# A change to a kernel

A Trainium2 kernel in Tile. Each change is traced through the code before it is run; then its result is given, and at the end why.

## The reference

~~~python
import numpy as np
import jax
import jax.numpy as jnp
def _softmax(x, axis=-1):
    return jax.nn.softmax(x, axis=axis)
def _gelu(x):
    return jax.nn.gelu(x, approximate=True)
def _silu(x):
    return jax.nn.silu(x)
def _sigmoid(x):
    return jax.nn.sigmoid(x)
def _layernorm(x, axis=-1, eps=1e-05):
    m = jnp.mean(x, axis=axis, keepdims=True)
    v = jnp.var(x, axis=axis, keepdims=True)
    return (x - m) / jnp.sqrt(v + eps)
def _scatter_add(tgt, idx, src, axis=0):
    return tgt.at[idx].add(src)
def _segment_sum(src, seg, n):
    return jax.ops.segment_sum(src, seg, n)
kernel_name = 'mk_cond_resid_d1_seqx_r4_8c6c49'
def setup_inputs(seed: int=0):
    np.random.seed(seed)
    _w = jnp.asarray
    def _rec_inputs():
        import jax
        import jax.numpy as jnp
        _rk = jax.random.key(seed)
        x = -0.0002928 + 1 * jax.random.normal(jax.random.fold_in(_rk, 1), (64, 64, 256), jnp.float32)
        _lenS = 64 - jax.random.randint(jax.random.fold_in(_rk, 7), (64,), 0, max(1, 64 // 4) + 1, jnp.int32)
        _lenS2 = 64 - jax.random.randint(jax.random.fold_in(_rk, 8), (64,), 0, max(1, 64 // 4) + 1, jnp.int32)
        cond_256 = -0.106481 + 1.03144 * jax.random.normal(jax.random.fold_in(_rk, 11), (64, 64), jnp.float32)
        return (x, cond_256)
    x, cond_256 = _rec_inputs()
    def _L0_cond_setup():
        import jax, jax.numpy as jnp
        import numpy as np
        TOP_K = 2
        EPS = 1e-06
        B, S, H, G, E, M = (2, 512, 256, 64, 8, 512)
        key = jax.random.key(seed)
        ks = jax.random.split(key, 16)
        s_h = 1.0 / np.sqrt(H)
        s_g = 1.0 / np.sqrt(G)
        s_m = 1.0 / np.sqrt(M)
        return {'x': jax.random.normal(ks[0], (B, S, H), jnp.float32), 'genre_embed': jax.random.normal(ks[1], (B, 1, G), jnp.float32), 'rms_w': jnp.ones((H,), jnp.float32), 'wg_W': jax.random.normal(ks[2], (H, E), jnp.float32) * s_h, 'wg_b': jnp.zeros((E,), jnp.float32), 'gg_W': jax.random.normal(ks[3], (G, E), jnp.float32) * s_g, 'gg_b': jnp.zeros((E,), jnp.float32), 'W1': jax.random.normal(ks[4], (E, H, M), jnp.float32) * s_h, 'b1': jnp.zeros((E, M), jnp.float32), 'W2': jax.random.normal(ks[5], (E, M, M), jnp.float32) * s_m, 'b2': jnp.zeros((E, M), jnp.float32), 'W3': jax.random.normal(ks[6], (E, M, H), jnp.float32) * s_m, 'b3': jnp.zeros((E, H), jnp.float32)}
    _L0_cond_all = _L0_cond_setup()
    _L0_cond_in = {k: v for k, v in _L0_cond_all.items() if k in ('rms_w', 'wg_W', 'wg_b', 'gg_W', 'gg_b', 'W1', 'b1', 'W2', 'b2', 'W3', 'b3')}
    del _L0_cond_all
    return {'x': x, 'cond_256': cond_256, 'L0_cond_rms_w': _L0_cond_in['rms_w'], 'L0_cond_wg_W': _L0_cond_in['wg_W'], 'L0_cond_wg_b': _L0_cond_in['wg_b'], 'L0_cond_gg_W': _L0_cond_in['gg_W'], 'L0_cond_gg_b': _L0_cond_in['gg_b'], 'L0_cond_W1': _L0_cond_in['W1'], 'L0_cond_b1': _L0_cond_in['b1'], 'L0_cond_W2': _L0_cond_in['W2'], 'L0_cond_b2': _L0_cond_in['b2'], 'L0_cond_W3': _L0_cond_in['W3'], 'L0_cond_b3': _L0_cond_in['b3']}
def reference(x, cond_256, L0_cond_rms_w, L0_cond_wg_W, L0_cond_wg_b, L0_cond_gg_W, L0_cond_gg_b, L0_cond_W1, L0_cond_b1, L0_cond_W2, L0_cond_b2, L0_cond_W3, L0_cond_b3):
    import jax
    import jax.numpy as jnp
    def _L0_cond_ref(x, genre_embed, rms_w, wg_W, wg_b, gg_W, gg_b, W1, b1, W2, b2, W3, b3):
        import jax, jax.numpy as jnp
        import numpy as np
        TOP_K = 2
        EPS = 1e-06
        E = W1.shape[0]
        var = jnp.mean(x * x, axis=-1, keepdims=True)
        xn = rms_w * (x * jax.lax.rsqrt(var + EPS))
        gate = xn @ wg_W + wg_b + (genre_embed @ gg_W + gg_b)
        gate_w = jax.nn.softmax(gate, axis=-1)
        topk_w, topk_i = jax.lax.top_k(gate_w, TOP_K)
        cw = jnp.sum(jax.nn.one_hot(topk_i, E, dtype=x.dtype) * topk_w[..., None], axis=-2)
        h1 = jax.nn.relu(jnp.einsum('bsh,ehm->bsem', x, W1) + b1)
        h2 = jax.nn.relu(jnp.einsum('bsem,emn->bsen', h1, W2) + b2)
        out_e = jnp.einsum('bsen,enh->bseh', h2, W3) + b3
        return jnp.einsum('bseh,bse->bsh', out_e, cw)
    x = x + _L0_cond_ref(x, cond_256[:, None, :], L0_cond_rms_w, L0_cond_wg_W, L0_cond_wg_b, L0_cond_gg_W, L0_cond_gg_b, L0_cond_W1, L0_cond_b1, L0_cond_W2, L0_cond_b2, L0_cond_W3, L0_cond_b3)
    return x
_drawn_inputs = setup_inputs
def setup_inputs(seed=0):
    import zlib
    import numpy as np
    out = dict(_drawn_inputs(seed))
    spreads = {'L0_cond_rms_w': (1.0, 0.2),
     'L0_cond_wg_b': (0.0, 0.1),
     'L0_cond_gg_b': (0.0, 0.1),
     'L0_cond_b1': (0.0, 0.32),
     'L0_cond_b2': (0.0, 0.1),
     'L0_cond_b3': (0.0, 0.1)}
    factors = {}
    for name, (base, spread) in spreads.items():
        noise = np.random.default_rng([zlib.crc32(name.encode()), seed]).standard_normal(out[name].shape)
        drawn = base * np.exp(spread * noise) if base else spread * noise
        out[name] = jnp.asarray(drawn.astype(out[name].dtype))
    for name, factor in factors.items():
        out[name] = (out[name] * factor).astype(out[name].dtype)
    return out
~~~

## The kernel

This version passes the check below.

~~~python
from contextlib import ExitStack
import concourse.bass as bass
import concourse.tile as tile
from concourse import mybir
from concourse.bass import ts
from concourse.masks import make_identity
from concourse._compat import with_exitstack
F32 = mybir.dt.float32
AF = mybir.ActivationFunctionType
ALU = mybir.AluOpType
AX = mybir.AxisListType
EPS = 1e-6
BIG = 3.0e38
@with_exitstack
def kernel_body(
    ctx: ExitStack,
    tc: tile.TileContext,
    x: bass.AP,
    cond: bass.AP,
    rms_w: bass.AP,
    wg_W: bass.AP,
    wg_b: bass.AP,
    gg_W: bass.AP,
    gg_b: bass.AP,
    W1: bass.AP,
    b1: bass.AP,
    W2: bass.AP,
    b2: bass.AP,
    W3: bass.AP,
    b3: bass.AP,
    out: bass.AP,
):
    nc = tc.nc
    P = 128
    B, S, H = x.shape
    G = cond.shape[1]
    E, _, M = W1.shape
    NT = B * S
    NI = NT // P
    TPB = 4
    NB = NI // TPB
    TB = TPB * P
    HC = H // P
    MC = M // P
    REP = P // B
    xr = x.rearrange("b s h -> (b s) h").rearrange("(p i) h -> p i h", p=P)
    outr = out.rearrange("b s h -> (b s) h").rearrange("(p i) h -> p i h", p=P)
    const = ctx.enter_context(tc.tile_pool(name="const", bufs=1))
    work = ctx.enter_context(tc.tile_pool(name="work", bufs=2))
    wpool = ctx.enter_context(tc.tile_pool(name="weights", bufs=2))
    hpool = ctx.enter_context(tc.tile_pool(name="hidden", bufs=3))
    ps_h = ctx.enter_context(tc.tile_pool(name="ps_h", bufs=4, space=bass.MemoryType.PSUM))
    ps_o = ctx.enter_context(tc.tile_pool(name="ps_o", bufs=2, space=bass.MemoryType.PSUM))
    ps_g = ctx.enter_context(tc.tile_pool(name="ps_g", bufs=1, space=bass.MemoryType.PSUM))
    ps_s = ctx.enter_context(tc.tile_pool(name="ps_s", bufs=1, space=bass.MemoryType.PSUM))
    vecs = const.tile([E * MC * 2 + HC, P], F32, name="vecs")
    nc.scalar.dma_start(vecs[0 : E * MC, :], b1.rearrange("e (c p) -> (e c) p", p=P))
    nc.scalar.dma_start(vecs[E * MC : 2 * E * MC, :], b2.rearrange("e (c p) -> (e c) p", p=P))
    nc.scalar.dma_start(vecs[2 * E * MC : 2 * E * MC + HC, :], rms_w.rearrange("(c p) -> c p", p=P))
    wg_sb = const.tile([P, HC, E], F32, name="wg_sb")
    nc.scalar.dma_start(wg_sb, wg_W.rearrange("(c p) e -> p c e", p=P))
    cond_sb = const.tile([B, G], F32, name="cond_sb")
    nc.scalar.dma_start(cond_sb, cond)
    gg_sb = const.tile([G + 2, E], F32, name="gg_sb")
    nc.scalar.dma_start(gg_sb[0:G, :], gg_W)
    nc.scalar.dma_start(gg_sb[G : G + 1, :], gg_b.unsqueeze(0))
    nc.scalar.dma_start(gg_sb[G + 1 : G + 2, :], wg_b.unsqueeze(0))
    b3_sb = const.tile([E, H], F32, name="b3_sb")
    nc.scalar.dma_start(b3_sb, b3)
    acc = []
    for j in range(NB):
        xt = const.tile([P, TPB, H], F32, tag=f"x{j}", name=f"x{j}")
        nc.sync.dma_start(xt, xr[:, ts(j, TPB), :])
        acc.append(xt)
    def load_weights(e):
        w1 = wpool.tile([P, HC, M], F32, tag="w1", name=f"w1_{e}")
        nc.sync.dma_start(w1, W1[e].rearrange("(c p) m -> p c m", p=P))
        w2 = wpool.tile([P, MC, M], F32, tag="w2", name=f"w2_{e}")
        nc.sync.dma_start(w2, W2[e].rearrange("(c p) n -> p c n", p=P))
        w3 = wpool.tile([P, MC, H], F32, tag="w3", name=f"w3_{e}")
        nc.sync.dma_start(w3, W3[e].rearrange("(c p) h -> p c h", p=P))
        return w1, w2, w3
    weights = {0: load_weights(0), 1: load_weights(1)}
    ident = const.tile([P, P], F32, name="ident")
    make_identity(nc, ident)
    rank = const.tile([P, E], F32, name="rank")
    for e in range(E):
        nc.gpsimd.memset(rank[:, e : e + 1], float(E - e))
    nv = 2 * E * MC + HC
    vps = ps_s.tile([P, nv], F32, tag="small", name="vps")
    nc.tensor.transpose(vps, vecs, ident[:nv, :nv])
    vT = const.tile([P, nv], F32, name="vT")
    nc.vector.tensor_copy(vT, vps)
    for c in range(HC):
        k = 2 * E * MC + c
        nc.vector.tensor_scalar(wg_sb[:, c, :], wg_sb[:, c, :], vT[:, k : k + 1], None, ALU.mult)
    cps = ps_s.tile([G, B], F32, tag="small", name="cps")
    nc.tensor.transpose(cps, cond_sb, ident[:B, :B])
    condT = const.tile([G + 2, B, REP], F32, name="condT")
    nc.vector.memset(condT[G : G + 2, :, :], 1.0)
    for r in range(REP):
        nc.vector.tensor_copy(condT[0:G, :, r], cps)
    gps = ps_s.tile([P, E], F32, tag="small", name="gps")
    nc.tensor.matmul(
        gps, lhsT=condT.rearrange("g b r -> g (b r)"), rhs=gg_sb, start=True, stop=True
    )
    ggate = const.tile([P, E], F32, name="ggate")
    nc.vector.tensor_copy(ggate, gps)
    xT = []
    ss = const.tile([P, NI], F32, name="ss")
    gate_ps = ps_g.tile([P, NI, E], F32, name="gate_ps")
    for j in range(NB):
        xTj = const.tile([P, HC, TB], F32, tag=f"xT{j}", name=f"xT{j}")
        for c in range(HC):
            tp = ps_h.tile([P, TB], F32, tag="ph", name=f"tp{j}_{c}")
            for k in range(TPB):
                nc.tensor.transpose(tp[:, ts(k, P)], acc[j][:, k, ts(c, P)], ident)
            nc.vector.tensor_copy(xTj[:, c, :], tp)
        for k in range(TPB):
            i = j * TPB + k
            sq = work.tile([P, H], F32, tag="sq", name=f"sq{i}")
            nc.scalar.activation(sq, acc[j][:, k, :], AF.Square, accum_out=ss[:, i : i + 1])
            for c in range(HC):
                nc.tensor.matmul(
                    gate_ps[:, i, :],
                    lhsT=xTj[:, c, ts(k, P)],
                    rhs=wg_sb[:, c, :],
                    start=(c == 0),
                    stop=(c == HC - 1),
                )
        xT.append(xTj)
    cw = const.tile([P, NI, E], F32, name="cw")
    def routing():
        def t2(name):
            return const.tile([P, NI], F32, name=name)
        def t3(name):
            return const.tile([P, NI, E], F32, name=name)
        def over_e(t):
            return t.unsqueeze(2).to_broadcast([P, NI, E])
        def over_i(t):
            return t.unsqueeze(1).to_broadcast([P, NI, E])
        var = t2("var")
        nc.vector.tensor_scalar(var, ss, 1.0 / H, EPS, ALU.mult, ALU.add)
        root = t2("root")
        nc.scalar.activation(root, var, AF.Sqrt)
        y = t2("y")
        nc.vector.reciprocal(y, root)
        t = t2("t")
        nc.vector.tensor_tensor(t, var, y, ALU.mult)
        nc.vector.tensor_tensor(t, t, y, ALU.mult)
        nc.vector.tensor_scalar(t, t, -0.5, 1.5, ALU.mult, ALU.add)
        rstd = t2("rstd")
        nc.vector.tensor_tensor(rstd, y, t, ALU.mult)
        gate = t3("gate")
        nc.vector.tensor_tensor(gate, gate_ps, over_e(rstd), ALU.mult)
        nc.vector.tensor_tensor(gate, gate, over_i(ggate), ALU.add)
        m1 = t2("m1")
        nc.vector.tensor_reduce(m1, gate, AX.X, ALU.max)
        w = t3("w")
        nc.vector.tensor_tensor(w, gate, over_e(m1), ALU.subtract)
        nc.scalar.activation(w, w, AF.Exp)
        den = t2("den")
        nc.vector.tensor_reduce(den, w, AX.X, ALU.add)
        nc.vector.reciprocal(den, den)
        nc.vector.tensor_tensor(w, w, over_e(den), ALU.mult)
        def pick(g, m, name):
            sc = t3(f"sc{name}")
            nc.vector.tensor_tensor(sc, g, over_e(m), ALU.is_equal)
            nc.vector.tensor_tensor(sc, sc, over_i(rank), ALU.mult)
            top = t2(f"top{name}")
            nc.vector.tensor_reduce(top, sc, AX.X, ALU.max)
            nc.vector.tensor_tensor(sc, sc, over_e(top), ALU.is_equal)
            return sc
        oh1 = pick(gate, m1, "1")
        nc.vector.scalar_tensor_tensor(gate, oh1, -BIG, gate, ALU.mult, ALU.add)
        m2 = t2("m2")
        nc.vector.tensor_reduce(m2, gate, AX.X, ALU.max)
        oh2 = pick(gate, m2, "2")
        nc.vector.tensor_tensor(oh1, oh1, oh2, ALU.add)
        nc.vector.tensor_tensor(cw, w, oh1, ALU.mult)
    routing()
    def layer1(e, j):
        h1 = hpool.tile([P, MC, TB], F32, tag="h1", name=f"h1_{e}_{j}")
        for m in range(MC):
            ph = ps_h.tile([P, TB], F32, tag="ph", name=f"p1_{e}_{j}_{m}")
            for c in range(HC):
                nc.tensor.matmul(
                    ph,
                    lhsT=weights[e][0][:, c, ts(m, P)],
                    rhs=xT[j][:, c, :],
                    start=(c == 0),
                    stop=(c == HC - 1),
                )
            k = e * MC + m
            nc.scalar.activation(h1[:, m, :], ph, AF.Relu, bias=vT[:, k : k + 1])
        return h1
    def layer2(e, j, h1):
        h2 = hpool.tile([P, MC, TB], F32, tag="h2", name=f"h2_{e}_{j}")
        for n in range(MC):
            ph = ps_h.tile([P, TB], F32, tag="ph", name=f"p2_{e}_{j}_{n}")
            for m in range(MC):
                nc.tensor.matmul(
                    ph,
                    lhsT=weights[e][1][:, m, ts(n, P)],
                    rhs=h1[:, m, :],
                    start=(m == 0),
                    stop=(m == MC - 1),
                )
            k = E * MC + e * MC + n
            nc.scalar.activation(h2[:, n, :], ph, AF.Relu, bias=vT[:, k : k + 1])
        return h2
    def layer3(e, j, h2):
        for k in range(TPB):
            i = j * TPB + k
            po = ps_o.tile([P, H], F32, tag="po", name=f"po_{e}_{j}_{k}")
            for n in range(MC):
                nc.tensor.matmul(
                    po,
                    lhsT=h2[:, n, ts(k, P)],
                    rhs=weights[e][2][:, n, :],
                    start=(n == 0),
                    stop=(n == MC - 1),
                )
            a = acc[j][:, k, :]
            nc.vector.scalar_tensor_tensor(a, po, cw[:, i, e : e + 1], a, ALU.mult, ALU.add)
    def add_b3(j):
        tp = ps_s.tile([E, TB], F32, tag="small", name=f"cwp{j}")
        for k in range(TPB):
            nc.tensor.transpose(tp[:, ts(k, P)], cw[:, j * TPB + k, :], ident)
        cwT = work.tile([E, TB], F32, tag="cwT", name=f"cwT{j}")
        nc.vector.tensor_copy(cwT, tp)
        for k in range(TPB):
            po = ps_o.tile([P, H], F32, tag="po", name=f"pb_{j}_{k}")
            nc.tensor.matmul(po, lhsT=cwT[:, ts(k, P)], rhs=b3_sb, start=True, stop=True)
            a = acc[j][:, k, :]
            nc.vector.tensor_tensor(a, po, a, ALU.add)
    steps = [(e, j) for e in range(E) for j in range(NB)]
    h1s, h2s = {}, {}
    for s in range(len(steps) + 2):
        if s < len(steps):
            h1s[s] = layer1(*steps[s])
        if 1 <= s <= len(steps):
            h2s[s - 1] = layer2(*steps[s - 1], h1s.pop(s - 1))
        if s >= 2:
            e, j = steps[s - 2]
            if e == 0:
                add_b3(j)
            layer3(e, j, h2s.pop(s - 2))
            if j == NB - 1 and e + 2 < E:
                weights[e + 2] = load_weights(e + 2)
            if e == E - 1:
                nc.sync.dma_start(outr[:, ts(j, TPB), :], acc[j])
_INS = [
    "x", "cond_256", "L0_cond_rms_w", "L0_cond_wg_W", "L0_cond_wg_b", "L0_cond_gg_W", "L0_cond_gg_b",
    "L0_cond_W1", "L0_cond_b1", "L0_cond_W2", "L0_cond_b2", "L0_cond_W3", "L0_cond_b3",
]
_OUTS = [((64, 64, 256), "float32")]
def kernel(**inputs):
    import numpy as _np
    import concourse.bacc as _bacc
    import concourse.tile as _tile
    from concourse import mybir as _mybir
    from concourse.bass_utils import run_bass_kernel_spmd as _run
    nc = _bacc.Bacc("TRN2", target_bir_lowering=False, num_devices=1)
    arrays, args = {}, []
    for name in _INS:
        a = _np.ascontiguousarray(inputs[name])
        arrays[f"in_{name}_dram"] = a
        args.append(nc.dram_tensor(f"in_{name}_dram", a.shape, _mybir.dt.from_np(a.dtype), kind="ExternalInput").ap())
    for i, (shape, dtype) in enumerate(_OUTS):
        dt = _mybir.dt.from_np(_np.dtype(dtype))
        args.append(nc.dram_tensor(f"out_{i}_dram", shape, dt, kind="ExternalOutput").ap())
    with _tile.TileContext(nc) as tc:
        kernel_body(tc, *args)
    r = _run(nc, [arrays], core_ids=[0])
    got = tuple(r.results[0][f"out_{i}_dram"] for i in range(len(_OUTS)))
    return got[0]
~~~

## The check

Each version is built for the chip and then run in the instruction-level simulator with its race detector on. The run must end, and the outputs must be finite and agree with the reference within bounds. A version can fail by a data race, a semaphore race, a deadlock, NaN or inf, wrong values, a read of memory that it has not written, or a refusal by the build. The simulator fills memory that was never written with NaN and refuses most reads of bytes that still belong to an earlier tile. Tile gives a tile its slot at its first write; tiles of one tag take their slots in the order in which the code first writes them, while other ready work may be reordered; a deadlock over slots is found when the kernel is built.

## Change 1, to the kernel above

~~~diff
--- before.py
+++ after.py
@@ -6,6 +6,8 @@
 from concourse.masks import make_identity
 from concourse._compat import with_exitstack
 F32 = mybir.dt.float32
+F16 = mybir.dt.float16
+I32 = mybir.dt.int32
 AF = mybir.ActivationFunctionType
 ALU = mybir.AluOpType
 AX = mybir.AxisListType
@@ -31,6 +33,7 @@
     out: bass.AP,
 ):
     nc = tc.nc
+    V = nc.vector
     P = 128
     B, S, H = x.shape
     G = cond.shape[1]
@@ -38,218 +41,568 @@
     NT = B * S
     NI = NT // P
     TPB = 4
-    NB = NI // TPB
-    TB = TPB * P
+    NG = NI // TPB
     HC = H // P
     MC = M // P
     REP = P // B
-    xr = x.rearrange("b s h -> (b s) h").rearrange("(p i) h -> p i h", p=P)
-    outr = out.rearrange("b s h -> (b s) h").rearrange("(p i) h -> p i h", p=P)
+    TOPK = 2
+    NA = 8
+    GA = NA // TPB
+    NB = NI - NA
+    BT = 128
+    NPAIR = NT * TOPK
+    NREST = (NPAIR - TOPK * BT + E * (BT - 1)) // BT
+    NSURE = (NPAIR - E * BT) // BT
+    GC = 16
+    NCH = TOPK * NI // GC
+    xrows = x.rearrange("b s h -> (b s) h")
+    orows = out.rearrange("b s h -> (b s) h")
+    xr = xrows.rearrange("(p i) h -> p i h", p=P)
+    our = orows.rearrange("(p i) h -> p i h", p=P)
+    cwdA = tc.dram_tile([NT, E], F32, name="cwdA")
+    cwdR = tc.dram_tile([NT, E], F32, name="cwdR")
     const = ctx.enter_context(tc.tile_pool(name="const", bufs=1))
-    work = ctx.enter_context(tc.tile_pool(name="work", bufs=2))
-    wpool = ctx.enter_context(tc.tile_pool(name="weights", bufs=2))
-    hpool = ctx.enter_context(tc.tile_pool(name="hidden", bufs=3))
-    ps_h = ctx.enter_context(tc.tile_pool(name="ps_h", bufs=4, space=bass.MemoryType.PSUM))
-    ps_o = ctx.enter_context(tc.tile_pool(name="ps_o", bufs=2, space=bass.MemoryType.PSUM))
-    ps_g = ctx.enter_context(tc.tile_pool(name="ps_g", bufs=1, space=bass.MemoryType.PSUM))
-    ps_s = ctx.enter_context(tc.tile_pool(name="ps_s", bufs=1, space=bass.MemoryType.PSUM))
-    vecs = const.tile([E * MC * 2 + HC, P], F32, name="vecs")
-    nc.scalar.dma_start(vecs[0 : E * MC, :], b1.rearrange("e (c p) -> (e c) p", p=P))
-    nc.scalar.dma_start(vecs[E * MC : 2 * E * MC, :], b2.rearrange("e (c p) -> (e c) p", p=P))
-    nc.scalar.dma_start(vecs[2 * E * MC : 2 * E * MC + HC, :], rms_w.rearrange("(c p) -> c p", p=P))
-    wg_sb = const.tile([P, HC, E], F32, name="wg_sb")
-    nc.scalar.dma_start(wg_sb, wg_W.rearrange("(c p) e -> p c e", p=P))
+    wall = ctx.enter_context(tc.tile_pool(name="wall", bufs=1))
+    psum = ctx.enter_context(tc.tile_pool(name="psum", bufs=1, space=bass.MemoryType.PSUM))
+    PB = [psum.tile([P, 512], F32, tag=f"pb{k}", name=f"pb{k}") for k in range(8)]
+    def buf(pool, shape, name, dt=F32):
+        return pool.tile(shape, dt, tag=name, name=name)
+    rings = {}
+    def ring(pool, shape, tag, bufs, b, dt=F32):
+        if tag not in rings:
+            rings[tag] = [buf(pool, shape, f"{tag}_{k}", dt) for k in range(bufs)]
+        return rings[tag][b % bufs]
+    rwT = const.tile([P, HC], F32, name="rwT")
+    nc.scalar.dma_start(rwT, rms_w.rearrange("(c p) -> p c", p=P))
+    wg_in = const.tile([P, HC, E], F32, name="wg_in")
+    nc.scalar.dma_start(wg_in, wg_W.rearrange("(c p) e -> p c e", p=P))
     cond_sb = const.tile([B, G], F32, name="cond_sb")
     nc.scalar.dma_start(cond_sb, cond)
     gg_sb = const.tile([G + 2, E], F32, name="gg_sb")
     nc.scalar.dma_start(gg_sb[0:G, :], gg_W)
     nc.scalar.dma_start(gg_sb[G : G + 1, :], gg_b.unsqueeze(0))
     nc.scalar.dma_start(gg_sb[G + 1 : G + 2, :], wg_b.unsqueeze(0))
-    b3_sb = const.tile([E, H], F32, name="b3_sb")
-    nc.scalar.dma_start(b3_sb, b3)
-    acc = []
-    for j in range(NB):
-        xt = const.tile([P, TPB, H], F32, tag=f"x{j}", name=f"x{j}")
-        nc.sync.dma_start(xt, xr[:, ts(j, TPB), :])
-        acc.append(xt)
-    def load_weights(e):
-        w1 = wpool.tile([P, HC, M], F32, tag="w1", name=f"w1_{e}")
-        nc.sync.dma_start(w1, W1[e].rearrange("(c p) m -> p c m", p=P))
-        w2 = wpool.tile([P, MC, M], F32, tag="w2", name=f"w2_{e}")
-        nc.sync.dma_start(w2, W2[e].rearrange("(c p) n -> p c n", p=P))
-        w3 = wpool.tile([P, MC, H], F32, tag="w3", name=f"w3_{e}")
-        nc.sync.dma_start(w3, W3[e].rearrange("(c p) h -> p c h", p=P))
-        return w1, w2, w3
-    weights = {0: load_weights(0), 1: load_weights(1)}
+    vecs = const.tile([2 * E * MC, P], F32, name="vecs")
+    nc.scalar.dma_start(vecs[0 : E * MC, :], b1.rearrange("e (c p) -> (e c) p", p=P))
+    nc.scalar.dma_start(vecs[E * MC : 2 * E * MC, :], b2.rearrange("e (c p) -> (e c) p", p=P))
+    b3_sb = const.tile([P, E, H], F32, name="b3_sb")
+    w1a = wall.tile([P, E, HC, M], F32, name="w1a")
+    w2a = wall.tile([P, E, MC, M], F32, name="w2a")
+    w3a = wall.tile([P, E, MC, H], F32, name="w3a")
+    big = wall.tile([P, NG - GA, TPB, H], F32, name="big")
+    bigf = big.rearrange("p j k h -> p (j k h)")
+    hid = wall.tile([P, 4, MC, BT], F32, name="hid")
     ident = const.tile([P, P], F32, name="ident")
     make_identity(nc, ident)
+    ones = const.tile([P, P], F32, name="ones")
+    nc.gpsimd.memset(ones, 1.0)
     rank = const.tile([P, E], F32, name="rank")
-    for e in range(E):
-        nc.gpsimd.memset(rank[:, e : e + 1], float(E - e))
-    nv = 2 * E * MC + HC
-    vps = ps_s.tile([P, nv], F32, tag="small", name="vps")
-    nc.tensor.transpose(vps, vecs, ident[:nv, :nv])
-    vT = const.tile([P, nv], F32, name="vT")
-    nc.vector.tensor_copy(vT, vps)
+    nc.gpsimd.iota(rank, [[-1, E]], base=E, channel_multiplier=0, allow_small_or_imprecise_dtypes=True)
+    tri = const.tile([P, P], F32, name="tri")
+    nc.gpsimd.affine_select(
+        out=tri, in_=ones, pattern=[[1, P]], compare_op=ALU.is_gt, fill=0.0, base=0, channel_multiplier=-1
+    )
+    seg = const.tile([P, E, NB], F32, name="seg")
+    nc.gpsimd.memset(seg, 1.0)
+    nc.gpsimd.memset(seg[:, :, 0:1], 0.0)
+    segA = const.tile([P, E, NA], F32, name="segA")
+    nc.gpsimd.memset(segA, 1.0)
+    nc.gpsimd.memset(segA[:, :, 0:1], 0.0)
+    iotx = const.tile([P, P, GC], F16, name="iotx")
+    nc.gpsimd.iota(iotx, [[1, P], [0, GC]], base=0, channel_multiplier=0, allow_small_or_imprecise_dtypes=True)
+    iot = const.tile([P, NREST], F32, name="iot")
+    nc.gpsimd.iota(iot, [[1, NREST]], base=0, channel_multiplier=0, allow_small_or_imprecise_dtypes=True)
+    tokc = const.tile([P, NI], F32, name="tokc")
+    nc.gpsimd.iota(tokc, [[1, NI]], base=-NT // 2, channel_multiplier=NI, allow_small_or_imprecise_dtypes=True)
+    tokv = const.tile([P, NI], F32, name="tokv")
+    tok16 = const.tile([P, NI], F16, name="tok16")
+    idxA = const.tile([P, E], I32, name="idxA")
+    idxR = const.tile([P, NREST], I32, name="idxR")
+    ebt = const.tile([P, NREST], I32, name="ebt")
+    nex = const.tile([P, 1], I32, name="nex")
+    vT = const.tile([P, 2, E, MC], F32, name="vT")
+    xin = [big[:, j % (NG - GA)] for j in range(NG)]
+    def load_x(j):
+        nc.sync.dma_start(xin[j], xr[:, ts(j, TPB), :])
+    for j in range(NG - GA):
+        load_x(j)
+    gx = ctx.enter_context(tc.tile_pool(name="gx", bufs=1))
+    def t2(name, n, dt=F32):
+        return buf(gx, [P, n], name, dt)
+    def t3(name, n):
+        return buf(gx, [P, n, E], name)
+    def te(name, dt=F32):
+        return buf(gx, [P, E], name, dt)
+    cw8B = t3("cw8B", NI)
+    nc.gpsimd.memset(cw8B, 0.0)
+    nc.gpsimd.dma_start(cwdA.rearrange("(p i) e -> p i e", p=P)[:, NA:NI, :], cw8B[:, NA:NI, :])
+    warm = te("warm")
+    nc.scalar.activation(warm, ones[:, 0:E], AF.Sqrt)
+    wg_sb = gx.tile([P, HC, 32], F32, name="wg_sb")
+    V.memset(wg_sb, 0.0)
     for c in range(HC):
-        k = 2 * E * MC + c
-        nc.vector.tensor_scalar(wg_sb[:, c, :], wg_sb[:, c, :], vT[:, k : k + 1], None, ALU.mult)
-    cps = ps_s.tile([G, B], F32, tag="small", name="cps")
+        V.tensor_scalar(wg_sb[:, c, 0:E], wg_in[:, c, :], rwT[:, c : c + 1], None, ALU.mult)
+    V.tensor_scalar(tokv, tokc, 0.0, None, ALU.is_ge)
+    V.tensor_tensor(tokv, tokv, tokc, ALU.add)
+    V.tensor_copy(tok16, tokv)
+    cps = PB[6][0:G, 0:B]
     nc.tensor.transpose(cps, cond_sb, ident[:B, :B])
-    condT = const.tile([G + 2, B, REP], F32, name="condT")
-    nc.vector.memset(condT[G : G + 2, :, :], 1.0)
+    condT = gx.tile([G + 2, B, REP], F32, name="condT")
+    V.memset(condT[G : G + 2, :, :], 1.0)
     for r in range(REP):
-        nc.vector.tensor_copy(condT[0:G, :, r], cps)
-    gps = ps_s.tile([P, E], F32, tag="small", name="gps")
-    nc.tensor.matmul(
-        gps, lhsT=condT.rearrange("g b r -> g (b r)"), rhs=gg_sb, start=True, stop=True
-    )
-    ggate = const.tile([P, E], F32, name="ggate")
-    nc.vector.tensor_copy(ggate, gps)
-    xT = []
-    ss = const.tile([P, NI], F32, name="ss")
-    gate_ps = ps_g.tile([P, NI, E], F32, name="gate_ps")
-    for j in range(NB):
-        xTj = const.tile([P, HC, TB], F32, tag=f"xT{j}", name=f"xT{j}")
-        for c in range(HC):
-            tp = ps_h.tile([P, TB], F32, tag="ph", name=f"tp{j}_{c}")
-            for k in range(TPB):
-                nc.tensor.transpose(tp[:, ts(k, P)], acc[j][:, k, ts(c, P)], ident)
-            nc.vector.tensor_copy(xTj[:, c, :], tp)
-        for k in range(TPB):
-            i = j * TPB + k
-            sq = work.tile([P, H], F32, tag="sq", name=f"sq{i}")
-            nc.scalar.activation(sq, acc[j][:, k, :], AF.Square, accum_out=ss[:, i : i + 1])
+        V.tensor_copy(condT[0:G, :, r], cps)
+    gps = PB[6][:, 64 : 64 + E]
+    nc.tensor.matmul(gps, lhsT=condT.rearrange("g b r -> g (b r)"), rhs=gg_sb, start=True, stop=True)
+    ggate = gx.tile([P, E], F32, name="ggate")
+    V.tensor_copy(ggate, gps)
+    ss = gx.tile([P, NI], F32, name="ss")
+    graw = gx.tile([P, NI, E], F32, name="graw")
+    tps = [0]
+    def squares(i):
+        sq = ring(gx, [P, H], "sq", 1, i)
+        nc.scalar.activation(sq, xin[i // TPB][:, i % TPB, :], AF.Square, accum_out=ss[:, i : i + 1])
+    def gates(j0, nq, evacs):
+        gT_ps = PB[3]
+        for q in range(nq):
+            j = j0 + q
             for c in range(HC):
+                n = tps[0]
+                tps[0] += 1
+                tp = PB[n % 3]
+                for k in range(TPB):
+                    nc.tensor.transpose(tp[:, ts(k, P)], xin[j][:, k, ts(c, P)], ident)
+                xTc = hid[:, n % 2].rearrange("p c t -> p (c t)")
+                if evacs[c] == "V":
+                    V.tensor_copy(xTc, tp)
+                else:
+                    nc.scalar.copy(xTc, tp)
                 nc.tensor.matmul(
-                    gate_ps[:, i, :],
-                    lhsT=xTj[:, c, ts(k, P)],
-                    rhs=wg_sb[:, c, :],
+                    gT_ps[32 * q : 32 * q + 32, :],
+                    lhsT=wg_sb[:, c, :],
+                    rhs=xTc,
                     start=(c == 0),
                     stop=(c == HC - 1),
                 )
-        xT.append(xTj)
-    cw = const.tile([P, NI, E], F32, name="cw")
-    def routing():
-        def t2(name):
-            return const.tile([P, NI], F32, name=name)
-        def t3(name):
-            return const.tile([P, NI, E], F32, name=name)
+        R = 32 * nq
+        gT = ring(gx, [P, TPB * P], "gTs", 1, 0)
+        V.tensor_copy(gT[0:R, :], gT_ps[0:R, :])
+        gtp = PB[4][:, 0 : TPB * R].rearrange("p (k r) -> p k r", k=TPB)
+        for k in range(TPB):
+            nc.tensor.transpose(gtp[:, k], gT[0:R, ts(k, P)], ident[0:R, 0:R])
+        V.tensor_copy(
+            graw[:, j0 * TPB : (j0 + nq) * TPB, :].rearrange("p (q k) e -> p q k e", q=nq),
+            gtp.rearrange("p k (q e) -> p q k e", q=nq)[:, :, :, 0:E],
+        )
+    def route(i0, i1, z):
+        n = i1 - i0
+        W = n * E
         def over_e(t):
-            return t.unsqueeze(2).to_broadcast([P, NI, E])
+            return t.unsqueeze(2).to_broadcast([P, n, E])
         def over_i(t):
-            return t.unsqueeze(1).to_broadcast([P, NI, E])
-        var = t2("var")
-        nc.vector.tensor_scalar(var, ss, 1.0 / H, EPS, ALU.mult, ALU.add)
-        root = t2("root")
+            return t.unsqueeze(1).to_broadcast([P, n, E])
+        var, root, y, t, rstd = (t2(f"{a}{z}", n) for a in ("var", "root", "y", "t", "rstd"))
+        V.tensor_scalar(var, ss[:, i0:i1], 1.0 / H, EPS, ALU.mult, ALU.add)
         nc.scalar.activation(root, var, AF.Sqrt)
-        y = t2("y")
-        nc.vector.reciprocal(y, root)
-        t = t2("t")
-        nc.vector.tensor_tensor(t, var, y, ALU.mult)
-        nc.vector.tensor_tensor(t, t, y, ALU.mult)
-        nc.vector.tensor_scalar(t, t, -0.5, 1.5, ALU.mult, ALU.add)
-        rstd = t2("rstd")
-        nc.vector.tensor_tensor(rstd, y, t, ALU.mult)
-        gate = t3("gate")
-        nc.vector.tensor_tensor(gate, gate_ps, over_e(rstd), ALU.mult)
-        nc.vector.tensor_tensor(gate, gate, over_i(ggate), ALU.add)
-        m1 = t2("m1")
-        nc.vector.tensor_reduce(m1, gate, AX.X, ALU.max)
-        w = t3("w")
-        nc.vector.tensor_tensor(w, gate, over_e(m1), ALU.subtract)
+        V.reciprocal(y, root)
+        V.tensor_tensor(t, var, y, ALU.mult)
+        V.tensor_tensor(t, t, y, ALU.mult)
+        V.tensor_scalar(t, t, -0.5, 1.5, ALU.mult, ALU.add)
+        V.tensor_tensor(rstd, y, t, ALU.mult)
+        yield 7 * n
+        gate = t3(f"gate{z}", n)
+        V.tensor_tensor(gate, graw[:, i0:i1, :], over_e(rstd), ALU.mult)
+        yield W
+        V.tensor_tensor(gate, gate, over_i(ggate), ALU.add)
+        yield W
+        m1, m2, top = (t2(f"{a}{z}", n) for a in ("m1", "m2", "top"))
+        V.tensor_reduce(m1, gate, AX.X, ALU.max)
+        yield W
+        w = t3(f"w{z}", n)
+        nc.gpsimd.tensor_tensor(w, gate, over_e(m1), ALU.subtract)
         nc.scalar.activation(w, w, AF.Exp)
-        den = t2("den")
-        nc.vector.tensor_reduce(den, w, AX.X, ALU.add)
-        nc.vector.reciprocal(den, den)
-        nc.vector.tensor_tensor(w, w, over_e(den), ALU.mult)
-        def pick(g, m, name):
-            sc = t3(f"sc{name}")
-            nc.vector.tensor_tensor(sc, g, over_e(m), ALU.is_equal)
-            nc.vector.tensor_tensor(sc, sc, over_i(rank), ALU.mult)
-            top = t2(f"top{name}")
-            nc.vector.tensor_reduce(top, sc, AX.X, ALU.max)
-            nc.vector.tensor_tensor(sc, sc, over_e(top), ALU.is_equal)
-            return sc
-        oh1 = pick(gate, m1, "1")
-        nc.vector.scalar_tensor_tensor(gate, oh1, -BIG, gate, ALU.mult, ALU.add)
-        m2 = t2("m2")
-        nc.vector.tensor_reduce(m2, gate, AX.X, ALU.max)
-        oh2 = pick(gate, m2, "2")
-        nc.vector.tensor_tensor(oh1, oh1, oh2, ALU.add)
-        nc.vector.tensor_tensor(cw, w, oh1, ALU.mult)
-    routing()
-    def layer1(e, j):
-        h1 = hpool.tile([P, MC, TB], F32, tag="h1", name=f"h1_{e}_{j}")
+        def pick(g, m, sc):
+            V.tensor_tensor(sc, g, over_e(m), ALU.is_equal)
+            yield W
+            V.tensor_tensor(sc, sc, over_i(rank), ALU.mult)
+            yield W
+            V.tensor_reduce(top, sc, AX.X, ALU.max)
+            yield W
+            V.tensor_tensor(sc, sc, over_e(top), ALU.is_equal)
+            yield W
+        oh1, oh2 = t3(f"oh1{z}", n), t3(f"oh2{z}", n)
+        yield from pick(gate, m1, oh1)
+        left = t3(f"left{z}", n)
+        V.scalar_tensor_tensor(left, oh1, -BIG, gate, ALU.mult, ALU.add)
+        yield W
+        V.tensor_reduce(m2, left, AX.X, ALU.max)
+        yield W
+        yield from pick(left, m2, oh2)
+        mask, inc = buf(gx, [P, E, n], f"mask{z}"), buf(gx, [P, E, n], f"inc{z}")
+        V.tensor_tensor(mask.rearrange("p e i -> p i e"), oh1, oh2, ALU.add)
+        yield W
+        V.tensor_tensor_scan(
+            inc.rearrange("p e i -> p (e i)"),
+            (segA if n == NA else seg).rearrange("p e i -> p (e i)"),
+            mask.rearrange("p e i -> p (e i)"),
+            0.0,
+            ALU.mult,
+            ALU.add,
+        )
+        yield 2 * W
+        cnt = te(f"cnt{z}")
+        V.tensor_copy(cnt, inc[:, :, n - 1])
+        offp = PB[6][:, 128 : 128 + 2 * E].rearrange("p (a e) -> p a e", a=2)
+        nc.tensor.matmul(offp[:, 0, :], lhsT=tri, rhs=cnt, start=True, stop=True)
+        nc.tensor.matmul(offp[:, 1, :], lhsT=ones, rhs=cnt, start=True, stop=True)
+        off = buf(gx, [P, 2, E], f"off{z}")
+        V.tensor_copy(off, offp)
+        yield 100
+        def weights(cwd):
+            den, d2 = t2(f"den{z}", n), t2(f"d2{z}", n)
+            V.tensor_reduce(den, w, AX.X, ALU.add)
+            yield W
+            V.reciprocal(den, den)
+            V.tensor_tensor(d2, m2, m1, ALU.subtract)
+            nc.scalar.activation(d2, d2, AF.Exp)
+            V.tensor_tensor(d2, d2, den, ALU.mult)
+            yield 3 * n
+            cw8, cwt = cw8B if n == NB else t3("cw8A", n), w
+            c8 = cw8[:, NI - n : NI, :] if n == NB else cw8
+            nc.gpsimd.tensor_tensor(c8, oh1, over_e(den), ALU.mult)
+            nc.gpsimd.tensor_tensor(cwt, oh2, over_e(d2), ALU.mult)
+            nc.gpsimd.tensor_tensor(c8, c8, cwt, ALU.add)
+            routed[z + "cw"] = cw8
+        routed[z] = (oh1, oh2, inc, off, weights, gate, left)
+    routed = {}
+    def extract(dst, slots, oh, tmp):
+        V.tensor_tensor(tmp, slots, oh, ALU.mult)
+        yield oh.shape[1] * E
+        V.tensor_reduce(dst, tmp, AX.X, ALU.add)
+        yield oh.shape[1] * E
+    def tokens(idx, tab, z, n):
+        a, b = t2(f"ia{z}", n), t2(f"ib{z}", n)
+        V.tensor_scalar(a, tab, 0.0, -1.0, ALU.is_gt, ALU.mult)
+        V.scalar_tensor_tensor(a, tab, float(NT // 2), a, ALU.add, ALU.add)
+        V.tensor_scalar(b, tab, 0.0, float(NT), ALU.is_equal, ALU.mult)
+        V.tensor_tensor(idx, a, b, ALU.add)
+    for i in range(NA):
+        squares(i)
+    gates(0, GA, "VV")
+    for j in range(NG - GA, NG):
+        load_x(j)
+    def load_weights(e):
+        nc.sync.dma_start(w1a[:, e], W1[e].rearrange("(c p) m -> p c m", p=P))
+        nc.sync.dma_start(w2a[:, e], W2[e].rearrange("(c p) n -> p c n", p=P))
+        nc.sync.dma_start(w3a[:, e], W3[e].rearrange("(c p) h -> p c h", p=P))
+    load_weights(0)
+    load_weights(1)
+    fillA = nc.sync.dma_start(our[:, 0:NA, :], xr[:, 0:NA, :])
+    load_weights(2)
+    nc.sync.dma_start(b3_sb, b3.unsqueeze(0).to_broadcast([P, E, H]))
+    for e in range(3, E):
+        load_weights(e)
+    fillB = nc.sync.dma_start(our[:, NA:NI, :], xr[:, NA:NI, :])
+    for _ in route(0, NA, "A"):
+        pass
+    oh1A, oh2A, incA, offA, weightsA, slotA, tmpA = routed["A"]
+    V.scalar_tensor_tensor(
+        slotA,
+        incA.rearrange("p e i -> p i e"),
+        -1.0,
+        offA[:, 0, :].unsqueeze(1).to_broadcast([P, NA, E]),
+        ALU.add,
+        ALU.add,
+    )
+    rkA = buf(gx, [P, TOPK, NA], "rkA")
+    lo16A = t2("lo16A", GC, F16)
+    mvA = buf(gx, [P, GC, E], "mvA", F16)
+    for k, oh in enumerate((oh1A, oh2A)):
+        for _ in extract(rkA[:, k, :], slotA, oh, tmpA):
+            pass
+    V.tensor_copy(lo16A, rkA.rearrange("p k i -> p (k i)"))
+    ohA = hid[:, 2:4].rearrange("p a c t -> p (a c t)").bitcast(F16).rearrange("p (r g) -> p r g", g=GC)
+    V.tensor_tensor(ohA, iotx, lo16A.unsqueeze(1).to_broadcast([P, P, GC]), ALU.is_equal)
+    for k, oh in enumerate((oh1A, oh2A)):
+        V.tensor_tensor(mvA[:, ts(k, NA), :], oh, tokv[:, 0:NA].unsqueeze(2).to_broadcast([P, NA, E]), ALU.mult)
+    tabA = PB[7][:, 0:E]
+    for g in range(GC):
+        nc.tensor.matmul(tabA, lhsT=ohA[:, :, g], rhs=mvA[:, g, :], start=(g == 0), stop=(g == GC - 1))
+    tokens(idxA, tabA, "A", E)
+    for _ in weightsA(cwdA):
+        pass
+    nc.gpsimd.dma_start(cwdA.rearrange("(p i) e -> p i e", p=P)[:, 0:NA, :], routed["Acw"])
+    vps = PB[6][:, 256 : 256 + 2 * E * MC]
+    nc.tensor.transpose(vps, vecs, ident[: 2 * E * MC, : 2 * E * MC])
+    V.tensor_copy(vT.rearrange("p l e c -> p (l e c)"), vps)
+    gates(GA, 4, "AA")
+    for i in range(NA, NI):
+        squares(i)
+    gates(GA + 4, NG - GA - 4, "AA")
+    def rest():
+        yield from route(NA, NI, "B")
+        oh1B, oh2B, incB, offB, weightsB, slotB, tmpB = routed["B"]
+        more, mm, nbf, endb, base, offs = (te(a) for a in ("more", "mm", "nbf", "endb", "base", "offs"))
+        nb_i = te("nb_i", I32)
+        V.tensor_scalar(more, offA[:, 1, :], float(-BT), 0.0, ALU.add, ALU.max)
+        V.tensor_tensor(mm, more, offB[:, 1, :], ALU.add)
+        V.tensor_scalar(nb_i, mm, float(BT - 1), None, ALU.add)
+        V.tensor_scalar(nb_i, nb_i, BT.bit_length() - 1, None, ALU.arith_shift_right)
+        V.tensor_copy(nbf, nb_i)
+        V.tensor_tensor_scan(endb, ones[:, 0:E], nbf, 0.0, ALU.mult, ALU.add)
+        V.tensor_scalar(nex, endb[:, E - 1 : E], float(-NSURE), None, ALU.add)
+        V.tensor_tensor(base, endb, nbf, ALU.subtract)
+        V.tensor_scalar(base, base, float(BT), None, ALU.mult)
+        V.tensor_tensor(offs, base, more, ALU.add)
+        V.scalar_tensor_tensor(offs, offB[:, 0, :], -1.0, offs, ALU.add, ALU.add)
+        yield 700
+        V.tensor_tensor(
+            slotB, incB.rearrange("p e i -> p i e"), offs.unsqueeze(1).to_broadcast([P, NB, E]), ALU.add
+        )
+        yield NB * E
+        sl = buf(gx, [P, TOPK, NI], "sl")
+        low = t2("low", NA)
+        for k, (ohA_, ohB_) in enumerate(((oh1A, oh1B), (oh2A, oh2B))):
+            yield from extract(sl[:, k, NA:NI], slotB, ohB_, tmpB)
+            yield from extract(sl[:, k, 0:NA], base.unsqueeze(1).to_broadcast([P, NA, E]), ohA_, tmpA)
+            V.scalar_tensor_tensor(sl[:, k, 0:NA], rkA[:, k, :], float(-BT), sl[:, k, 0:NA], ALU.add, ALU.add)
+            V.tensor_scalar(low, rkA[:, k, :], float(BT), float(-4 * NPAIR), ALU.is_lt, ALU.mult)
+            V.tensor_tensor(sl[:, k, 0:NA], sl[:, k, 0:NA], low, ALU.add)
+            yield 300
+        slf = sl.rearrange("p k i -> p (k i)")
+        N2 = TOPK * NI
+        sli, sub = t2("sli", N2, I32), t2("sub", N2, I32)
+        lo16, hi16 = t2("lo16", N2, F16), t2("hi16", N2, F16)
+        V.tensor_copy(sli, slf)
+        V.tensor_scalar(sub, sli, P - 1, None, ALU.bitwise_and)
+        V.tensor_copy(lo16, sub)
+        V.tensor_scalar(sli, sli, P.bit_length() - 1, None, ALU.arith_shift_right)
+        V.tensor_copy(hi16, sli)
+        yield 500
+        tab = PB[7][:, 0:NREST]
+        LW, HW = P * GC // 2, NREST * GC // 2
+        for c in range(NCH):
+            cols = slice(c * GC, (c + 1) * GC)
+            b0 = (c % 2) * (LW + HW)
+            ohl = bigf[:, b0 : b0 + LW].bitcast(F16).rearrange("p (r g) -> p r g", g=GC)
+            ohh = bigf[:, b0 + LW : b0 + LW + HW].bitcast(F16).rearrange("p (t g) -> p t g", g=GC)
+            V.tensor_tensor(ohl, iotx, lo16[:, cols].unsqueeze(1).to_broadcast([P, P, GC]), ALU.is_equal)
+            yield P * GC // 2
+            V.tensor_tensor(
+                ohh, iotx[:, 0:NREST, :], hi16[:, cols].unsqueeze(1).to_broadcast([P, NREST, GC]), ALU.is_equal
+            )
+            yield NREST * GC // 2
+            i0 = c * GC % NI
+            V.tensor_tensor(
+                ohh, ohh, tok16[:, i0 : i0 + GC].unsqueeze(1).to_broadcast([P, NREST, GC]), ALU.mult
+            )
+            for g in range(GC):
+                nc.tensor.matmul(
+                    tab,
+                    lhsT=ohl[:, :, g],
+                    rhs=ohh[:, :, g],
+                    start=(c == 0 and g == 0),
+                    stop=(c == NCH - 1 and g == GC - 1),
+                )
+            yield NREST * GC // 2
+        tokens(idxR, tab, "R", NREST)
+        yield 600
+        ebf = t2("ebf", NREST)
+        ebc = rings["gTs"][0][:, 0 : NREST * (E - 1)].rearrange("p (t e) -> p t e", e=E - 1)
+        V.tensor_tensor(
+            ebc,
+            iot.unsqueeze(2).to_broadcast([P, NREST, E - 1]),
+            endb[:, 0 : E - 1].unsqueeze(1).to_broadcast([P, NREST, E - 1]),
+            ALU.is_ge,
+        )
+        yield 600
+        V.tensor_reduce(ebf, ebc, AX.X, ALU.add)
+        V.tensor_copy(ebt, ebf)
+        yield 700
+        yield from weightsB(cwdR)
+        cw8 = routed["Bcw"]
+        nc.gpsimd.tensor_copy(cw8[:, 0:NA, :], routed["Acw"])
+        nc.gpsimd.dma_start(cwdR.rearrange("(p i) e -> p i e", p=P), cw8)
+    run = ctx.enter_context(tc.tile_pool(name="run", bufs=1))
+    ww, xT, h1s, h2s, ex, cgs = {}, {}, {}, {}, {}, {}
+    adds = []
+    def index(b):
+        return idxA[:, b : b + 1] if b < E else idxR[:, b - E : b - E + 1]
+    def gather(b):
+        g = ring(run, [P, H], "xg", 3, b)
+        cg = ring(run, [P, E], "cg", 5, b)
+        if b < 5:
+            nc.gpsimd.memset(cg, 0.0)
+        if b < 3:
+            nc.gpsimd.memset(g, 0.0)
+        for dst, src in ((g, xrows), (cg, (cwdA if b < E else cwdR)[:, :])):
+            nc.gpsimd.indirect_dma_start(
+                out=dst,
+                out_offset=None,
+                in_=src,
+                in_offset=bass.IndirectOffsetOnAxis(ap=index(b), axis=0),
+                bounds_check=NT - 1,
+                oob_is_err=False,
+            )
+        cgs[b] = cg
+    def transpose_x(b):
+        g = rings["xg"][b % 3]
+        tp = PB[4][:, 0 : HC * BT].rearrange("p (c t) -> p c t", c=HC)
+        for c in range(HC):
+            nc.tensor.transpose(tp[:, c, :], g[:, ts(c, P)], ident)
+        xTb = ring(run, [P, HC, BT], "xTb", 2, b)
+        V.tensor_copy(xTb, tp)
+        xT[b] = xTb
+    st1 = bigf[:, 0 : HC * M].rearrange("p (c m) -> p c m", c=HC)
+    st3 = bigf[:, HC * M : HC * M + MC * H].rearrange("p (c h) -> p c h", c=MC)
+    st2 = bigf[:, HC * M + MC * H :].rearrange("p (s c m) -> p s c m", s=2, c=MC)
+    def stage_1(b):
+        if b < E:
+            ww[b] = [w1a[:, b], vT[:, :, b, :], w2a[:, b], w3a[:, b]]
+            return
+        loads, (e,) = nc.values_load_multi_w_load_instructions(
+            ebt[0:1, b - E : b - E + 1],
+            engines=[mybir.EngineType.DVE],
+            min_val=0,
+            max_val=E - 1,
+            skip_runtime_bounds_check_because="a count of E - 1 comparisons",
+        )
+        for ld in loads:
+            tc.keep_in_program_order(ld)
+        e = ex[b] = bass.ds(e, 1)
+        w1 = st1
+        bb = ring(run, [P, 2, MC], "bb", 3, b)
+        V.tensor_copy(w1, w1a[:, e].rearrange("p e c m -> p (e c) m"))
+        V.tensor_copy(bb.unsqueeze(2), vT[:, :, e])
+        ww[b] = [w1, bb, None, None]
+    def stage_2(b):
+        if b < E:
+            return
+        w2 = st2[:, b % 2]
+        V.tensor_copy(w2, w2a[:, ex[b]].rearrange("p e c m -> p (e c) m"))
+        ww[b][2] = w2
+    def stage_3(b):
+        cg = cgs.pop(b)
+        bc = ring(run, [P, H], "bc", 2, b)
+        if b < E:
+            cw, b3e = cg[:, b : b + 1], b3_sb[:, b, :]
+        else:
+            e = ex.pop(b)
+            w3 = st3
+            V.tensor_copy(w3, w3a[:, e].rearrange("p e c m -> p (e c) m"))
+            ww[b][3] = w3
+            cw = ring(run, [P, 1], "cw", 3, b)
+            V.tensor_copy(cw, cg[:, e])
+            b3e = b3_sb[:, e].rearrange("p e h -> p (e h)")
+        V.tensor_scalar(bc, b3e, cw, None, ALU.mult)
+        ww[b] += [cw, bc]
+    def layer1(b):
+        w1, bb = ww[b][0:2]
+        xTb = xT.pop(b)
+        h1 = hid[:, b % 2]
         for m in range(MC):
-            ph = ps_h.tile([P, TB], F32, tag="ph", name=f"p1_{e}_{j}_{m}")
+            ph = PB[m][:, 0:BT]
             for c in range(HC):
                 nc.tensor.matmul(
-                    ph,
-                    lhsT=weights[e][0][:, c, ts(m, P)],
-                    rhs=xT[j][:, c, :],
-                    start=(c == 0),
-                    stop=(c == HC - 1),
+                    ph, lhsT=w1[:, c, ts(m, P)], rhs=xTb[:, c, :], start=(c == 0), stop=(c == HC - 1)
                 )
-            k = e * MC + m
-            nc.scalar.activation(h1[:, m, :], ph, AF.Relu, bias=vT[:, k : k + 1])
-        return h1
-    def layer2(e, j, h1):
-        h2 = hpool.tile([P, MC, TB], F32, tag="h2", name=f"h2_{e}_{j}")
+            nc.scalar.activation(h1[:, m, :], ph, AF.Relu, bias=bb[:, 0, m : m + 1])
+        h1s[b] = h1
+    def layer2(b):
+        _, bb, w2 = ww[b][0:3]
+        h1 = h1s.pop(b)
+        h2 = hid[:, 2 + b % 2]
         for n in range(MC):
-            ph = ps_h.tile([P, TB], F32, tag="ph", name=f"p2_{e}_{j}_{n}")
+            ph = PB[n][:, 0:BT]
             for m in range(MC):
                 nc.tensor.matmul(
-                    ph,
-                    lhsT=weights[e][1][:, m, ts(n, P)],
-                    rhs=h1[:, m, :],
-                    start=(m == 0),
-                    stop=(m == MC - 1),
+                    ph, lhsT=w2[:, m, ts(n, P)], rhs=h1[:, m, :], start=(m == 0), stop=(m == MC - 1)
                 )
-            k = E * MC + e * MC + n
-            nc.scalar.activation(h2[:, n, :], ph, AF.Relu, bias=vT[:, k : k + 1])
-        return h2
-    def layer3(e, j, h2):
-        for k in range(TPB):
-            i = j * TPB + k
-            po = ps_o.tile([P, H], F32, tag="po", name=f"po_{e}_{j}_{k}")
-            for n in range(MC):
-                nc.tensor.matmul(
-                    po,
-                    lhsT=h2[:, n, ts(k, P)],
-                    rhs=weights[e][2][:, n, :],
-                    start=(n == 0),
-                    stop=(n == MC - 1),
-                )
-            a = acc[j][:, k, :]
-            nc.vector.scalar_tensor_tensor(a, po, cw[:, i, e : e + 1], a, ALU.mult, ALU.add)
-    def add_b3(j):
-        tp = ps_s.tile([E, TB], F32, tag="small", name=f"cwp{j}")
-        for k in range(TPB):
-            nc.tensor.transpose(tp[:, ts(k, P)], cw[:, j * TPB + k, :], ident)
-        cwT = work.tile([E, TB], F32, tag="cwT", name=f"cwT{j}")
-        nc.vector.tensor_copy(cwT, tp)
-        for k in range(TPB):
-            po = ps_o.tile([P, H], F32, tag="po", name=f"pb_{j}_{k}")
-            nc.tensor.matmul(po, lhsT=cwT[:, ts(k, P)], rhs=b3_sb, start=True, stop=True)
-            a = acc[j][:, k, :]
-            nc.vector.tensor_tensor(a, po, a, ALU.add)
-    steps = [(e, j) for e in range(E) for j in range(NB)]
-    h1s, h2s = {}, {}
-    for s in range(len(steps) + 2):
-        if s < len(steps):
-            h1s[s] = layer1(*steps[s])
-        if 1 <= s <= len(steps):
-            h2s[s - 1] = layer2(*steps[s - 1], h1s.pop(s - 1))
+            nc.scalar.activation(h2[:, n, :], ph, AF.Relu, bias=bb[:, 1, n : n + 1])
+        h2s[b] = h2
+    def layer3(b):
+        w3, cw, bc = ww.pop(b)[3:6]
+        h2 = h2s.pop(b)
+        y = ring(run, [P, H], "y", 2, b)
+        po = PB[5][:, 0:H]
+        for n in range(MC):
+            nc.tensor.matmul(po, lhsT=h2[:, n, :], rhs=w3[:, n, :], start=(n == 0), stop=(n == MC - 1))
+        V.scalar_tensor_tensor(y, po, cw, bc, ALU.mult, ALU.add)
+        add = nc.gpsimd.indirect_dma_start(
+            out=orows,
+            out_offset=bass.IndirectOffsetOnAxis(ap=index(b), axis=0),
+            in_=y,
+            in_offset=None,
+            bounds_check=NT - 1,
+            oob_is_err=False,
+            compute_op=ALU.add,
+        )
+        if b < E:
+            tc.declare_no_dep(add.ins, fillB.ins, reason="the first E tiles hold tokens of the first part alone")
+        behind = [adds[-1]] if adds else [fillA]
+        if b == E:
+            behind.append(fillB)
+        for a in behind:
+            tc.add_manual_dep(
+                add.ins,
+                a.ins.name,
+                mybir.DependencyInfo(mybir.DependencyClass.Sync, mybir.DependencyReason.DATA),
+                reason="a token's row is read and written back",
+            )
+        adds.append(add)
+    def step(s, last):
+        if s + 2 < last:
+            gather(s + 2)
+        if s < last:
+            layer1(s)
+        if s + 1 < last:
+            transpose_x(s + 1)
+            stage_1(s + 1)
+        if 1 <= s <= last:
+            layer2(s - 1)
+        if s + 1 < last:
+            stage_2(s + 1)
         if s >= 2:
-            e, j = steps[s - 2]
-            if e == 0:
-                add_b3(j)
-            layer3(e, j, h2s.pop(s - 2))
-            if j == NB - 1 and e + 2 < E:
-                weights[e + 2] = load_weights(e + 2)
-            if e == E - 1:
-                nc.sync.dma_start(outr[:, ts(j, TPB), :], acc[j])
+            layer3(s - 2)
+        if 1 <= s <= last:
+            stage_3(s - 1)
+    gather(0)
+    stage_1(0)
+    gather(1)
+    transpose_x(0)
+    other = rest()
+    SURE = E + NSURE
+    CUT = SURE - 2
+    for s in range(E - 2):
+        step(s, SURE)
+        spent = 0
+        while spent < 4500:
+            cost = next(other, None)
+            if cost is None:
+                break
+            spent += cost + 80
+    for _ in other:
+        pass
+    ENGS = (mybir.EngineType.PE, mybir.EngineType.DVE, mybir.EngineType.Activation, mybir.EngineType.Pool)
+    nextra = nc.values_load(
+        nex[0:1, 0:1],
+        min_val=0,
+        max_val=NREST - NSURE,
+        skip_runtime_bounds_check_because="the tiles behind the first E are NSURE to NREST",
+    )
+    for s in range(E - 2, CUT):
+        if s == CUT - 1:
+            tc.switch_hint({e: nextra for e in ENGS}, NREST - NSURE + 1, "tail")
+        step(s, SURE)
+    kept = (ww, xT, h1s, h2s, ex, cgs)
+    state = [{k: list(v) if isinstance(v, list) else v for k, v in d.items()} for d in kept]
+    done = list(adds)
+    for k in tc.Switch(nextra, NREST - NSURE + 1, hint="tail"):
+        for d, old in zip(kept, state):
+            d.clear()
+            d.update({b: list(v) if isinstance(v, list) else v for b, v in old.items()})
+        adds[:] = done
+        for s in range(CUT, SURE + k + 2):
+            step(s, SURE + k)
 _INS = [
     "x", "cond_256", "L0_cond_rms_w", "L0_cond_wg_W", "L0_cond_wg_b", "L0_cond_gg_W", "L0_cond_gg_b",
     "L0_cond_W1", "L0_cond_b1", "L0_cond_W2", "L0_cond_b2", "L0_cond_W3", "L0_cond_b3",
~~~

### Trace

1. Hunks in order.
 - Header: adds `F16`, `I32`, `V`.
 - Constants: `NA=8`, `GA=2`, `NB=24`, `BT=128`, `NREST`, `NSURE`, `GC=16`; DRAM tiles `cwdA`, `cwdR`.
 - Pools: `const`, `wall`, `gx`, `run`, all bufs=1 with unique tags; PSUM is eight fixed banks `PB[0..7]`; `ring` makes fixed buffers.
 - Weights are resident (`w1a`, `w2a`, `w3a`); `big` holds x, later one-hots, later staged weights; `hid` holds xT, a one-hot, then h1/h2.
 - Routing: `gates`, `route`, `tokens`, `rest` sort token-expert pairs into 128-row tiles.
 - Compute: indirect gather, three layers, accumulating scatter into `orows`, which `fillA` and `fillB` pre-fill with x; a `Switch` covers 0 to 13 extra tiles.

2. SBUF bytes per partition, each tile rounded up to 32.
 - `const`: 17280 (b3_sb 8192, iotx 4096, three 512 squares, vecs 512, seg 768, the rest small).
 - `wall`: 32768+65536+32768+24576+8192 = 163840.
 - `gx`: shared 6080, route A 2464, rkA/lo16A/mvA/index temporaries 416, route B 6432, rest 2144 = 17536.
 - `run`: xg 3072, cg 160, xTb 2048, bb 96, bc 2048, cw 96, y 2048 = 9568.
 - Total 208224. The Trainium skill's SBUF page gives about 208 KiB usable, so about 4,600 remain. PSUM is 8 tiles of 512 fp32, exactly 8 banks.

3. Tile counts. NT=4096, so 8192 pairs. Part A has 1024 tokens and 2048 pairs; the first E tiles take min(count,128) per expert. Since no expert can hold more than 1024 of them, at least 256 pairs are taken, and at most 1024. Rest is at most 7936, giving (7936+1016)//128 = 69 = NREST; at least 7168, giving 56 = NSURE. `nex` lies in 0..13, matching `max_val=NREST - NSURE` and the 14-way switch.

4. Are token numbers exact in fp16? `tokc` runs -2048..2047; adding `is_ge` gives -2048..-1 and 1..2048, all exact fp16 integers, with 0 left for an empty slot. `tokens`: -2048 maps to 0; 2048 maps to 2048+2048-1=4095; 0 maps to 2048+4096=6144, above `bounds_check=NT - 1`, hence skipped. Each table cell sums one nonzero product, so it is exact.

5. Slots. `tri` keeps j-p>0, so `offp[:,0]` is an exclusive prefix over partitions; `ones` gives totals. The scan restarts where `seg` is 0. Part A slots can reach 1023, exact in fp16, and those of 128 or more match nothing in `iotx` 0..127. In `rest`, A pairs get base+rank-128, while ranks below 128 are pushed by -32768, so `hi16` is negative and unmatched. B pairs get base+more+prefix. Four chunks of 16 cover 64 columns, and `i0` goes 0,16,0,16. Correct.

6. Aliases in `big`. Loads 6 and 7 reuse slots 0 and 1 after `gates(0, GA, "VV")` and the A squares, in program order through the same tile, so Tile holds the WAR. One-hots use 2*(1024+552)=3152 of 6144 elements, after all x reads. Staging uses 1024+1024+4096=6144 exactly. The first dynamic `stage_1(8)` is at s=7, after `for _ in other: pass` at s=5's end. `ohA` takes 128*16*2=4096 bytes, exactly `hid[:, 2:4]`.

7. PSUM groups. `gT_ps[32 * q : 32 * q + 32, :]` puts each q in its own quadrant; the Trainium skill's PSUM page says `first_mm` clears only the bank in written quadrants. The zero-padded 32-column `wg_sb` fills the quadrant. `tab` accumulates 64 matmuls in PB[7], and no other live group uses that bank. `offp` has two complete single matmuls in PB[6]; clearing bits leaves data. Each fp32 instruction has at most one PSUM input.

8. Ring depth.
 - `cg`, five buffers: gather(b) at step b-2, last read by `layer3(b)` at step b+2, when gather(b+4) has already been written; (b+4)%5 differs from b%5. Middle trip b=7: gather(11) uses slot 1, b uses slot 2.
 - `xg` 3: gather(s+2) precedes transpose_x(s+1), different slots.
 - `st1` and `st3`: rewritten only after layer1 and layer3 of the previous tile. `st2[b%2]`: stage_2(b+2) follows layer2(b) in step b+1. `bc`, `y`, `xTb`, `hid` also hold.

9. First reads. Do skipped rows leave NaN? `if b < 5` and `if b < 3` memset every ring buffer once before its gather, and later contents are finite. `cwdA` is written in both parts, `NA:NI` and `0:NA`, `cwdR` whole. `idxA` and `vT` are written before `gather(0)` and `stage_1(0)`; `idxR` is first used by gather(8) at s=6, after `rest` has ended.

10. Output ordering. Could `declare_no_dep(add.ins, fillB.ins, ...)` expose a race? `idxA` comes from `tokv[:, 0:NA]`, rows 32p+i with i<8; `fillB` writes `our[:, NA:NI, :]`, i from 8 to 31. Rows are disjoint and empty slots are skipped. The first add waits on `fillA`; each later add waits with Sync on `adds[-1]`; b=8 adds `fillB`. The DMA page warns that an accumulate loses another write landing in between; completion waits prevent that here. One tile holds one expert, so a token never repeats inside one DMA. How the detector treats an indirect destination is not printed.

11. Tail. CUT=62. After step 61, `ex` holds 61 and 62, gathers reach 63, h1 holds 61, h2 holds 60. Each case restores these dictionaries and `adds[:] = done`. With k=13 the last index is idxR column 68, in range; the last step, 78, runs layer3(76). With k=0, step 65 runs layer3(63). Every pair is consumed.

12. Values. Top-1 weight is 1/den, top-2 is exp(m2-m1)/den; y = po*cw + b3*cw is added onto x. fp32 is kept in the layers. `ebt` counts endb thresholds, at most 7, so the register index is in range. `load_weights` and the fills on the sync queue wait on nothing later, so no cycle appears.

13. Weighing: no printed line yields a fault. The riskiest access is the first E scatters running beside `fillB`; `tokv[:, 0:NA]` together with `our[:, NA:NI, :]` closes it by disjoint rows. Remaining doubt is the margin of about 4,600 bytes and the builder's handling of the switch. The forecast is a pass.

Verdict before the run: it passes the check (chance of passing: 77 in 100).

### Result

The version passed the check.

## Why change 1 passed

A near version gave wrong values:

~~~text
output 0 (64, 64, 256): relative error 9.404e-02 (under 2e-2 is asked for); farthest at (11, 38, 81): 0.24230772256851196 for -2.318281412124634
~~~

From that version to this one:

~~~diff
--- before.py
+++ after.py
@@ -127,16 +127,4 @@
     for j in range(NG - GA):
         load_x(j)
-    def load_weights(e):
-        nc.sync.dma_start(w1a[:, e], W1[e].rearrange("(c p) m -> p c m", p=P))
-        nc.sync.dma_start(w2a[:, e], W2[e].rearrange("(c p) n -> p c n", p=P))
-        nc.sync.dma_start(w3a[:, e], W3[e].rearrange("(c p) h -> p c h", p=P))
-    load_weights(0)
-    load_weights(1)
-    fillA = nc.sync.dma_start(our[:, 0:NA, :], xr[:, 0:NA, :])
-    load_weights(2)
-    nc.sync.dma_start(b3_sb, b3.unsqueeze(0).to_broadcast([P, E, H]))
-    for e in range(3, E):
-        load_weights(e)
-    fillB = nc.sync.dma_start(our[:, NA:NI, :], xr[:, NA:NI, :])
     gx = ctx.enter_context(tc.tile_pool(name="gx", bufs=1))
     def t2(name, n, dt=F32):
@@ -303,4 +291,16 @@
     for j in range(NG - GA, NG):
         load_x(j)
+    def load_weights(e):
+        nc.sync.dma_start(w1a[:, e], W1[e].rearrange("(c p) m -> p c m", p=P))
+        nc.sync.dma_start(w2a[:, e], W2[e].rearrange("(c p) n -> p c n", p=P))
+        nc.sync.dma_start(w3a[:, e], W3[e].rearrange("(c p) h -> p c h", p=P))
+    load_weights(0)
+    load_weights(1)
+    fillA = nc.sync.dma_start(our[:, 0:NA, :], xr[:, 0:NA, :])
+    load_weights(2)
+    nc.sync.dma_start(b3_sb, b3.unsqueeze(0).to_broadcast([P, E, H]))
+    for e in range(3, E):
+        load_weights(e)
+    fillB = nc.sync.dma_start(our[:, NA:NI, :], xr[:, NA:NI, :])
     for _ in route(0, NA, "A"):
         pass
@@ -430,6 +430,6 @@
     def gather(b):
         g = ring(run, [P, H], "xg", 3, b)
-        cg = ring(run, [P, E], "cg", 4, b)
-        if b < 4:
+        cg = ring(run, [P, E], "cg", 5, b)
+        if b < 5:
             nc.gpsimd.memset(cg, 0.0)
         if b < 3:
~~~

The riskiest place is the ring behind `cg`. `gather(b)` writes it at step b-2. For b < E, `stage_3` sets `cw` to the view `cg[:, b : b + 1]`, and `layer3(b)` reads that view at step b+2. `step` begins with `gather(s + 2)`, so gather(b+4) stands in the code before that read.

With `ring(run, [P, E], "cg", 4, b)`, gather(4) refills slot 0 before layer3(0) reads column 0. The same happens to tiles 0 to 7, through gathers 4 to 11. Each takes the weights of other tokens, while `bc` was made one step earlier with the right ones. Tile follows code order for these two conflicting accesses to `cg`, so this is no race: the values are finite and wrong, as the message says. Its farthest element, (11, 38), is token 742 = 32·23 + 6; i = 6 is below `NA`, so it belongs to the first part, from which alone the first E tiles draw their tokens; pairs of that part beyond 128 for an expert go to later tiles.

With five buffers the slot is refilled by gather(b+5) at step b+3, after `layer3(b)`. Tiles from E on copy the weight in `stage_3`, at step b+1, and were safe with four.

The diff also moves the weight loads and the two fills later in the code; nothing between the two places touches what they write, so the ring is what changes the values. The rule comes from the code's own order. The message names no tile, so the match with the element is likely rather than shown.

On a chip. No chip run of this version is shown, and a pass in the simulator leaves that open.

The trace in hindsight. The forecast was right. Step 8 decided it: it set the last read in `layer3(b)` at step b+2, noted that gather(b+4) is already written, and showed that five slots keep them apart; recounted, 11 % 5 = 1 and 7 % 5 = 2. It did not say that only tiles below E hold a view.

The SBUF total recounts to 208224 with about 4,600 left, and the tile counts to 69 and 56.

Step 10 admitted that the detector's treatment of an indirect destination is not printed, and step 13 left the switch open. The pass settles both, and the space, for this checker only. Step 13 ranked the scatter beside `fillB` as riskiest, while the near version broke at step 8's ring.

To carry over. Where a hand-made ring of buffers feeds a software pipeline, find the last read through any view kept from the buffer, and check that the gather refilling that slot comes later in the code, since ordering by code order does not protect the old value.
